# A change to a kernel

A Trainium2 kernel in Tile. Each change is traced through the code before it is run; then its result is given, and at the end why.

## The inputs

From the reference program:

~~~python
kernel_name = 'mk_decoder_preln_d4_seqx_r8_8d0b15'
~~~

The reference program's inputs, by name, type and shape:

~~~text
x: float32 [4, 256, 256]
ctx_1024: float32 [4, 256, 128]
fside_BxSx2_0: float32 [4, 256, 2]
L0_attn_W_qkv: float32 [768, 256]
L0_attn_W_out: float32 [256, 256]
L0_xattn_in_proj_w: float32 [256, 128]
L0_xattn_conv_w: float32 [256, 4]
L0_xattn_conv_b: float32 [256]
L0_xattn_x_proj_w: float32 [40, 256]
L0_xattn_dt_proj_w: float32 [256, 8]
L0_xattn_dt_proj_b: float32 [256]
L0_xattn_A_log: float32 [256, 16]
L0_xattn_D: float32 [256]
L0_ffn_gate_w: float32 [16, 256]
L0_ffn_w_gate: float32 [16, 176, 256]
L0_ffn_w_up: float32 [16, 176, 256]
L0_ffn_w_down: float32 [16, 256, 176]
L1_attn_wq: float32 [256, 256]
L1_attn_wk: float32 [256, 256]
L1_attn_wv: float32 [256, 256]
L1_attn_wo: float32 [256, 256]
L1_xattn_in_proj_w: float32 [256, 128]
L1_xattn_conv_w: float32 [256, 1, 4]
L1_xattn_conv_b: float32 [256]
L1_xattn_x_proj_w: float32 [40, 256]
L1_xattn_dt_proj_w: float32 [256, 8]
L1_xattn_dt_proj_b: float32 [256]
L1_xattn_A_log: float32 [256, 16]
L1_xattn_D: float32 [256]
L1_ffn_gate_w: float32 [1024, 256]
L1_ffn_up_w: float32 [1024, 256]
L1_ffn_down_w: float32 [256, 1024]
L2_attn_Wq: float32 [256, 256]
L2_attn_bq: float32 [256]
L2_attn_Wk: float32 [128, 256]
L2_attn_bk: float32 [128]
L2_attn_Wv: float32 [128, 256]
L2_attn_bv: float32 [128]
L2_attn_Wo: float32 [256, 256]
L2_attn_bo: float32 [256]
L2_attn_rand_matrix: float32 [8, 16]
L2_xattn_Wq: float32 [128, 128]
L2_xattn_bq: float32 [128]
L2_xattn_Wk: float32 [128, 128]
L2_xattn_bk: float32 [128]
L2_ffn_gate_w: float32 [8, 256]
L2_ffn_w_gate: float32 [8, 256, 176]
L2_ffn_w_up: float32 [8, 256, 176]
L2_ffn_w_down: float32 [8, 176, 256]
L2_ffn_sw_gate: float32 [256, 704]
L2_ffn_sw_up: float32 [256, 704]
L2_ffn_sw_down: float32 [704, 256]
L2_ffn_shared_gate_w: float32 [256, 1]
L3_attn_W_in: float32 [256, 256]
L3_attn_b_in: float32 [256]
L3_attn_W_decay: float32 [256, 256]
L3_attn_b_decay: float32 [256]
L3_attn_W_gate: float32 [256, 256]
L3_attn_b_gate: float32 [256]
L3_attn_W_out: float32 [256, 256]
L3_attn_b_out: float32 [256]
L3_attn_decay_bias: float32 [256]
L3_xattn_Wq: float32 [256, 256]
L3_xattn_Wkv: float32 [128, 512]
L3_xattn_Wout: float32 [256, 256]
L3_xattn_bout: float32 [256]
L3_ffn_gate_weight: float32 [64, 256]
L3_ffn_gate_up_proj: float32 [64, 192, 256]
L3_ffn_down_proj: float32 [64, 256, 96]
~~~

## The kernel

This version passes the check below. Parts that the changes do not touch are left out, as marked.

~~~python
from contextlib import ExitStack, contextmanager
import numpy as np
import concourse.bass as bass
from concourse import mybir
F32 = mybir.dt.float32
BF16 = mybir.dt.bfloat16
I32 = mybir.dt.int32
AF = mybir.ActivationFunctionType
ALU = mybir.AluOpType
AX = mybir.AxisListType
B, S, D = 4, 256, 256
T = B * S
P = 128
NT = T // P
KC = D // P
CTX = 128
NSTATE = 16
NEG = -1e30
ROUND = 12582912.0
TWO_PI_HI = 6.28125
TWO_PI_LO = 0.0019353071795864769
PI_IN = 3.1415925
FP8_ROUND = 1.5 * 2.0**20
RSQRT = 0x5F3759DF
CB, DTB, ALOG, DSKIP, NPAR = 0, 1, 2, 18, 19
COLS = {"bq": 0, "bk": 2, "xq": 3, "xk": 4, "b_in": 5, "b_decay": 7, "decay_bias": 9, "b_gate": 11}
NCOL = 13
MOE = {0: (16, 6, 448, 4, 176), 2: (8, 2, 324, 3, 176), 3: (64, 4, 128, 1, 96)}
AT_ONCE = {0: 1, 2: 1, 3: 4}
SLOTS = max(e * cap for e, _, cap, _, _ in MOE.values())
NOWHERE = 2.0**20
RANKS = 2048
BY_TOKEN = (2, 3)
# ... lines 34 to 68 left out
def _axial():
    f = np.float32
    freqs = f(10000.0) ** (-np.arange(2, dtype=f) / f(2))
    d = np.arange(P) // 8 % 8
    return ((d[None] // 4 == np.arange(2)[:, None]) * freqs[d % 4 // 2][None]).astype(f)
_CONST = {}
# ... lines 75 to 79 left out
NCONST = sum(n for _, n in _CONST.values())
NKEPT = _CONST["causal"][0]
def _k_major(w):
    return w.reshape(-1, P, w.shape[-1]).transpose(1, 0, 2)
def _heads_apart(w):
    return w.reshape(len(w), 2, 8, 16, -1).transpose(0, 1, 3, 2, 4).reshape(w.shape)
def _in_slots(w, hd, bias=None):
    n = 64 // hd
    out = np.zeros((n, P // n, 4, w.shape[-1]), w.dtype)
    out[:, :hd] = w.reshape(4, n, hd, -1).transpose(1, 2, 0, 3)
    if bias is not None:
        out[0, hd, 0] = bias
    return out.reshape(P, 4, -1)
def _cols(v):
    return v.reshape(-1, P).T
def _experts_in(gate, up):
    n = gate.shape[2]
    if n <= P:
        w = np.concatenate((gate, up), axis=2)
    else:
        gap = np.zeros(gate.shape[:2] + (64 - (n - P),), gate.dtype)
        w = np.concatenate((gate[:, :, :P], up[:, :, :P], gate[:, :, P:], gap, up[:, :, P:]), axis=2)
    return w.reshape(w.shape[0], KC, P, -1).transpose(2, 0, 1, 3)
def _experts_out(w):
    e, i, d = w.shape
    if i <= P:
        return w[:, :, None, :].transpose(1, 0, 2, 3)
    n = -(-i // P)
    w = np.concatenate((w, np.zeros((e, n * P - i, d), w.dtype)), axis=1)
    return w.reshape(e, n, P, d).transpose(2, 0, 1, 3)
def _ssm_par(q, pre):
    per = [q[pre + k].reshape(D, 1) for k in ("conv_b", "dt_proj_b")]
    per += [q[pre + "A_log"], q[pre + "D"].reshape(D, 1)]
    return _k_major(np.concatenate(per, axis=1))
# ... lines 114 to 176 left out
RESIDENT = ("router0", "Wk2", "Wv2", "feats2", "cols", "xWq2", "xWk2", "router2", "axial", "router3")
TURNS = (
# ... lines 179 to 183 left out
class Part:
    def __init__(self, sbuf, psum, banks, norms):
        self.sbuf, self.psum, self.norms = sbuf, psum, norms
        self.roles = {r: (k.split()[0], n) for k, n in banks.items() for r in k.split()}
    def tile(self, shape, dt, name, bufs=1, tag=None):
        return self.sbuf.tile(shape, dt, tag=tag or name, name=name, bufs=bufs)
    def f2(self, name, bufs=2, dt=F32):
        return self.tile([P, 2, S], dt, name, bufs)
    def sm(self, shape, name, dt=F32, bufs=2):
        return self.tile(shape, dt, name, bufs)
    def ps(self, role):
        tag, bufs = self.roles[role]
        return self.psum.tile([P, 512], F32, tag=tag, name=role, bufs=bufs)
class Decoder:
    def __init__(self, ctx, tc, dram, out):
        self.tc, self.nc, self.dram, self.out = tc, tc.nc, dram, out
        nc = self.nc
        pool = lambda name, bufs, **kw: ctx.enter_context(tc.tile_pool(name=name, bufs=bufs, **kw))
        self.keep = pool("keep", 1)
        self.scratch = pool("scratch", 1, space=bass.MemoryType.DRAM)
        self.n_evict = 0
        const = self.keep.tile([P, NKEPT], F32, tag="const", name="const")
        self.resets = self.keep.tile([P, KC, S], F32, tag="resets", name="resets")
        extra = self.resets.rearrange("p k s -> p (k s)")[:, : NCONST - NKEPT]
        self.c = {
            k: const[:, o : o + n] if o < NKEPT else extra[:, o - NKEPT : o - NKEPT + n]
            for k, (o, n) in _CONST.items()
        }
# ... lines 212 to 214 left out
        self.x = [self.keep.tile([P, 2, D], F32, tag=f"x{b}", name=f"x{b}") for b in range(B)]
        self.ctx = self.keep.tile([P, B, S + 3], F32, tag="ctx", name="ctx")
        nc.sync.dma_start(self.ctx, dram["ctx"])
    def load_rest(self):
# ... lines 219 to 230 left out
        for k, src in (("tri", "tri"), ("ident16", "ident"), ("mask0", "causal"), ("mask1", "causalT")):
            self.h[k] = self.keep.tile([P, P], BF16, tag=k, name=k)
            nc.vector.tensor_copy(self.h[k], self.c[src])
        self.h["ones"] = self.keep.tile([P, P], BF16, tag="ones16", name="ones16")
# ... lines 235 to 237 left out
    def load(self, k, pool=None):
        self.w[k] = (pool or self.keep).tile(list(self.dram[k].shape), F32, tag=k, name=k)
        self.nc.sync.dma_start(self.w[k], self.dram[k])
    def load_row(self, k, pool):
        n = self.dram[k].shape[1]
        self.w[k] = pool.tile([P, n], F32, tag=k, name=k)
        self.nc.sync.dma_start(self.w[k], self.dram[k].to_broadcast([P, n]))
    def late(self, k):
        self.w[k] = self.keep.tile([P, 4, D], F32, tag="wout", name=k)
        self.nc.sync.dma_start(self.w[k], self.dram[k])
    def weights(self, turn):
        for k in TURNS[turn]:
            w = self.keep.tile([P, 512], F32, tag="turns", name=k, bufs=6)
            self.w[k] = w.rearrange("p (k n) -> p k n", n=D) if k != "Wkv3" else w
            self.nc.sync.dma_start(self.w[k], self.dram[k])
    @contextmanager
    def part(self, name, side, banks, norms=2):
        pool = lambda kind, **kw: self.tc.tile_pool(name=name + kind, bufs=1, side=side, reuse_waits="tile", **kw)
        with pool("") as sbuf, pool("_ps", space=bass.MemoryType.PSUM) as psum:
            yield Part(sbuf, psum, banks, norms)
    def mm(self, out, lhsT, rhs, start=True, stop=True):
        return self.nc.tensor.matmul(out, lhsT, rhs, start=start, stop=stop).ins
    def copy(self, out, in_):
        self.n_evict += 1
        if self.n_evict % 4:
            self.nc.scalar.copy(out, in_)
        else:
            self.nc.vector.tensor_copy(out, in_)
    def rsqrt(self, pool, y, v, shape, name):
        nc = self.nc
        a = pool.sm(shape, f"{name}_a")
        nc.vector.tensor_scalar(y.bitcast(I32), v.bitcast(I32), -0.5, float(RSQRT), ALU.mult, ALU.add)
        for _ in range(3):
            nc.vector.tensor_mul(a, y, y)
            nc.vector.scalar_tensor_tensor(a, a, -0.5, v, ALU.mult, ALU.mult)
            nc.vector.scalar_tensor_tensor(y, a, 1.5, y, ALU.add, ALU.mult)
    def norms(self, pool, bs, name="h", tag=None):
        nc, n = self.nc, 2 * len(bs)
        sm = lambda k, shape: pool.sm([P] + shape, f"{name}_{k}")
        st, mv, var, rstd, shift = (
            sm(k, shape) for k, shape in (("st", [n, 6]), ("mv", [n, 2]), ("var", [n]), ("rstd", [n]), ("shift", [n]))
        )
        xs = [self.x[b][:, t, :] for b in bs for t in range(2)]
# ... lines 281 to 287 left out
        hs = [pool.tile([P, 2, D], F32, name, pool.norms, tag) for _ in bs]
# ... lines 289 to 293 left out
    def after(self, i, other):
        order = mybir.DependencyInfo(mybir.DependencyClass.NoSync, mybir.DependencyReason.DATA)
        self.tc.add_manual_dep(i, other.name, order, reason="it is needed sooner")
    def norm(self, pool, b, name="h"):
        return self.norms(pool, [b], name)[0]
    def turn(self, pool, src, name="hT", role="tp", banks=None):
        ps, dst = (banks or pool).ps(role), pool.f2(name)
        for k in range(KC):
            for t in range(2):
                o = k * S + t * P
                self.nc.tensor.transpose(ps[:, o : o + P], src[:, t, k * P : (k + 1) * P], self.ident)
        self.copy(dst, ps.rearrange("p (k s) -> p k s", k=2))
        return dst
    def project(self, pool, w, src, chunks=2):
        ps = pool.ps("pr").rearrange("p (m s) -> p m s", m=2)
        n = src.shape[1]
        for m in range(chunks):
            for k in range(n):
                self.mm(ps[:, m, :], w[:, k, m * P : (m + 1) * P], src[:, k, :], k == 0, k == n - 1)
        return ps[:, :chunks, :]
    def out_x(self, pool, b, lhs, rhs, scale=None, bias=None):
        nc = self.nc
        if bias is not None:
            nc.gpsimd.tensor_add(self.x[b], self.x[b], self.w[bias][:, None, :].to_broadcast([P, 2, D]))
        ps = pool.ps("ox")
        for t in range(2):
            o = ps[:, t * D : (t + 1) * D]
            for k, l in enumerate(lhs):
                self.mm(o, l[:, t * P : (t + 1) * P], rhs[:, k, :], k == 0, k == len(lhs) - 1)
        self.add_x(b, ps, scale)
    def add_x(self, b, ps, scale=None):
        xs = self.x[b].rearrange("p t d -> p (t d)")
        if scale is None:
            self.nc.vector.tensor_add(xs, xs, ps)
        else:
            self.nc.vector.scalar_tensor_tensor(xs, ps, scale, xs, ALU.mult, ALU.add)
    def col(self, name, i=0):
        c = COLS[name] + i
        return self.w["cols"][:, c : c + 1]
    def both(self, table):
        return table[:, None, :].to_broadcast([P, 2, S])
    def reduce_angle(self, out, src, tmp):
        nc = self.nc
        nc.vector.tensor_scalar(tmp, src, float(1 / (2 * np.pi)), ROUND, ALU.mult, ALU.add)
        nc.vector.tensor_scalar(tmp, tmp, ROUND, None, ALU.subtract)
        nc.vector.scalar_tensor_tensor(out, tmp, -TWO_PI_HI, src, ALU.mult, ALU.add)
        nc.vector.scalar_tensor_tensor(out, tmp, -TWO_PI_LO, out, ALU.mult, ALU.add)
        nc.vector.tensor_scalar(out, out, PI_IN, -PI_IN, ALU.min, ALU.max)
    def sin_cos(self, sin, cos, angle):
        nc = self.nc
        nc.scalar.activation(sin, angle, AF.Sin)
        nc.scalar.activation(cos, angle, AF.Sin, scale=0.5)
        nc.vector.tensor_mul(cos, cos, cos)
        nc.vector.tensor_scalar(cos, cos, -2.0, 1.0, ALU.mult, ALU.add)
    def attn0(self, pool, b):
        nc = self.nc
        hT = self.turn(pool, self.norm(pool, b))
        q, k, kv, ks, kvs = (pool.f2(n) for n in ("q0", "k0", "kv0", "ks0", "kvs0"))
        flat = lambda a: a.rearrange("p k s -> p (k s)")
        for dst, w in ((q, "w_q0"), (k, "w_k0")):
            ps = self.project(pool, self.w[w], hT)
# ... lines 355 to 369 left out
    def ssm(self, n, pool):
# ... lines 371 to 374 left out
        taps = pool.tile([P, 4, D], F32, tag="db", name="taps", bufs=4)
# ... lines 376 to 378 left out
        )
        a_neg = pool.sm([P, 2, NSTATE], "a_neg")
        nc.scalar.activation(a_neg, par[:, :, ALOG : ALOG + NSTATE], AF.Exp)
        nc.vector.tensor_scalar(a_neg, a_neg, -1.0, None, ALU.mult)
        decays = [pool.tile([P, 2, 512], F32, tag="da", name="da", bufs=3) for _ in range(3)]
        for da in decays:
            nc.gpsimd.memset(da.rearrange("p e (b s) -> p e b s", b=2)[:, :, :, 0:1], 0.0)
        col = lambda eh, c: par[:, eh, c : c + 1]
        return n, pool, col, taps, a_neg, decays
    def ssm_terms(self, n, pool, col, taps, a_neg, decays, nb):
        nc = self.nc
        xproj, dtw = (self.w[f"{k}{n}"] for k in ("xproj", "dtw"))
        big = lambda name, bufs: pool.tile([P, 2, 512], F32, tag=name, name=name, bufs=bufs)
# ... lines 392 to 405 left out
        xd = pool.tile([40, 512], F32, tag="xd", name="xd", bufs=1)
        nc.vector.tensor_copy(xd, ps[:40])
        bc = self.scratch.tile([40, 512], F32, tag=f"bc{n}{nb}", name=f"bc{n}{nb}")
# ... lines 409 to 424 left out
    def ssm_states(self, n, pool, col, taps, a_neg, decays, nb, terms, meanwhile=()):
        nc = self.nc
        u, delta, du, bc_rows = terms
        flat = lambda a: a.rearrange("p e s -> p (e s)")
        pairs = n == 1
        meanwhile = dict(meanwhile)
        acc = [pool.ps("y") for _ in range(2)]
        rows = bc_rows[8:40, :].rearrange("(c s) l -> s c l", c=2)
        seq = lambda a: a.rearrange("p (b s) -> p b s", b=2)[:, :, 1:]
        for s in range(NSTATE):
            if s in meanwhile:
                meanwhile[s]()
            bs, cs = (pool.tile([P, 512], F32, tag=k, name=k, bufs=n) for k, n in (("bs", 3), ("cs", 4)))
# ... lines 438 to 440 left out
            db = pool.tile([P, 2, 512], F32, tag="db", name="db", bufs=4)
            for eh in range(2):
                nc.scalar.activation(
                    seq(da[:, eh, :]), seq(delta[:, eh, :]), AF.Exp, scale=a_neg[:, eh, s : s + 1],
                )
            both = lambda a: a[:, None, :].to_broadcast([P, 2, 512])
            i = nc.gpsimd.tensor_tensor(db, du, both(bs), ALU.mult).ins
            if s < 4 and n == 1:
# ... lines 449 to 458 left out
        y = self.keep.tile([P, 2, 512], F32, tag="ssm_y", name="ssm_y", bufs=2)
# ... lines 460 to 462 left out
    def ssm_gate(self, pool, bs):
        gates = []
        for h in self.norms(pool, bs, "z", "h"):
            th = pool.f2("zt", 1)
            self.nc.scalar.activation(th, h, AF.Tanh, scale=0.5)
            self.nc.vector.scalar_tensor_tensor(h, th, 1.0, h, ALU.add, ALU.mult)
            gates.append(h)
        return gates
    def ssm_out(self, pool, b, z, y, banks=None):
        nc = self.nc
        nc.vector.tensor_tensor(z, y[:, :, b % 2 * S : (b % 2 + 1) * S], z, ALU.mult)
        ps = (banks or pool).ps("ox")
        for lh in range(2):
            for eh in range(2):
                o = lh * D + eh * P
                nc.tensor.transpose(ps[:, o : o + P], z[:, eh, lh * P : (lh + 1) * P], self.ident)
        self.add_x(b, ps, 0.5)
    def clear_slots(self):
        nc = self.nc
        self.xs = self.scratch.tile([SLOTS, D], F32, tag="xs", name="xs")
        self.ys = self.scratch.tile([SLOTS, D], F32, tag="ys", name="ys")
        self.fence = self.keep.tile([P, 1], F32, tag="fence", name="fence")
        zero = self.zero = self.keep.tile([P, D], F32, tag="zero", name="zero")
        nc.gpsimd.memset(zero, 0.0)
        rows = self.xs.rearrange("(c p b) d -> c p b d", c=4, p=P)
        n = rows.shape[2]
        self.cleared = [
            nc.sync.dma_start(rows[c], zero[:, None, :].to_broadcast([P, n, D])).ins for c in range(4)
        ]
    def moe(self, n):
        E = MOE[n][0]
        s = lambda name, shape, dt=F32: self.keep.tile([P] + shape, dt, tag=f"moe_{name}", name=f"{name}{n}")
        st = {
            "cw": s("cw", [NT, 64])[:, :, :E], "mask": s("mask", [NT, 64], BF16)[:, :, :E],
            "weight": s("weight", [NT, 8]), "row": s("row", [NT, 8], I32), "gate": s("gate", [NT]),
            "h": self.scratch.tile([B, S, D], F32, tag=f"h{n}", name=f"h{n}"),
            "sent": [[] for _ in range(MOE[n][1])], "routed": {},
        }
        if n in BY_TOKEN:
            st["wants"] = self.scratch.tile([E * MOE[n][2], 1], I32, tag=f"wants{n}", name=f"wants{n}")
            st["unset"] = self.nc.sync.dma_start(st["wants"], self.dram["unset"][: E * MOE[n][2]]).ins
            st["place"] = s("place", [NT, MOE[n][1]], I32)
            for j in range(MOE[n][1]):
                self.nc.vector.tensor_scalar(st["place"][:, :, j], self.c[f"first{n}"], float(j), None, ALU.add)
        return st
    def route(self, pool, n, bs, st, hs, hTs):
        nc, tc, c = self.nc, self.tc, self.c
        E, k, cap, blocks, _ = MOE[n]
        nt = 2 * len(bs)
        full = [P, nt, E]
        two = slice(2 * bs[0], 2 * bs[0] + nt)
        te = lambda name: pool.sm([P, nt, 64], name)[:, :, :E]
        w = self.w[f"router{n}"]
        ne = w.shape[2]
        lg = pool.ps("rt")[:, : nt * ne].rearrange("p (t e) -> p t e", t=nt)
        for t in range(nt):
            for kc in range(KC):
                tok = slice(t % 2 * P, (t % 2 + 1) * P)
                self.mm(lg[:, t, :], hTs[t // 2][:, kc, tok], w[:, kc, :], kc == 0, kc == KC - 1)
        if n == 2:
            gate = st["gate"][:, two]
            nc.scalar.activation(gate, lg[:, :, E], AF.Tanh, scale=0.5)
            nc.vector.tensor_scalar(gate, gate, 0.5, 0.5, ALU.mult, ALU.add)
        p, m, s = te("prob"), pool.sm([P, nt], "mx"), pool.sm([P, nt], "sum")
        nc.vector.tensor_reduce(m, lg[:, :, :E], AX.X, ALU.max)
        nc.vector.tensor_tensor(p, lg[:, :, :E], m[:, :, None].to_broadcast(full), ALU.subtract)
# ... lines 529 to 531 left out
        nc.vector.tensor_tensor(p, p, s[:, :, None].to_broadcast(full), ALU.mult)
        top, mask = pool.sm([P, nt, 8], "top"), te("chosen")
        for t in range(nt):
            nc.vector.max(top[:, t, :], p[:, t, :])
        nc.vector.memset(top[:, :, k:], -1.0)
        for t in range(nt):
            nc.vector.match_replace(mask[:, t, :], top[:, t, :], p[:, t, :], -2.0)
        nc.vector.tensor_scalar(mask, mask, -2.0, None, ALU.is_equal)
        cw, m16 = st["cw"][:, two, :], st["mask"]
        nc.vector.tensor_copy(m16[:, two, :], mask)
        nc.vector.tensor_mul(cw, p, mask)
        if n:
            nc.vector.tensor_reduce(s, top[:, :, :k], AX.X, ALU.add)
            if n == 3:
                nc.vector.tensor_scalar(s, s, 1e-12, None, ALU.max)
            nc.vector.reciprocal(s, s)
            nc.vector.tensor_mul(cw, cw, s[:, :, None].to_broadcast(full))
        rank = pool.ps("rk")[:, : nt * E].rearrange("p (t e) -> p t e", t=nt)
        for t in range(nt):
            at = two.start + t
            self.mm(rank[:, t, :], self.h["tri"], m16[:, at, :], True, at == 0)
            for u in range(at):
                st["ranked"] = self.mm(rank[:, t, :], self.h["ones"], m16[:, u, :], False, u == at - 1)
        key, have = te("key"), te("have")
        nc.vector.tensor_tensor(key, rank, c[f"key{n}"][:, None, :].to_broadcast(full), ALU.add)
        nc.vector.tensor_mul(key, key, mask)
        keys = pool.sm([P, nt, 8], "keys")
        for t in range(nt):
            nc.vector.max(keys[:, t, :], key[:, t, :])
        ints = lambda name: pool.sm([P, nt, 8], name, I32)
        pair, at, none, slot = (ints(name) for name in ("pair", "at", "none", "slot"))
        nc.vector.tensor_scalar(pair, keys, -1.0, None, ALU.add)
        nc.vector.tensor_scalar(at, pair, RANKS - 1, None, ALU.bitwise_and)
        nc.vector.tensor_scalar(slot, pair, RANKS.bit_length() - 1, None, ALU.arith_shift_right)
        nc.vector.tensor_scalar(none, at, float(cap), NOWHERE, ALU.is_ge, ALU.mult)
        if n in BY_TOKEN:
            cell = ints("cell")
            if blocks == 1:
                nc.vector.scalar_tensor_tensor(cell, at, float(E), slot, ALU.mult, ALU.add)
                nc.vector.tensor_add(cell, cell, none)
        nc.vector.scalar_tensor_tensor(slot, slot, float(cap - RANKS), pair, ALU.mult, ALU.add)
        row = st["row"][:, two, :]
        nc.vector.scalar_tensor_tensor(row, at, float(cap), slot, ALU.is_lt, ALU.mult)
        nc.vector.tensor_add(slot, slot, none)
        if n in BY_TOKEN and blocks > 1:
            cell = slot
        for b, h in zip(bs, hs):
            nc.sync.dma_start(st["h"][b].rearrange("(t p) d -> p t d", p=P), h)
        for t in range(nt):
            st["routed"][two.start + t] = hs[t // 2][:, t % 2, :], slot[:, t, :], n in BY_TOKEN and cell[:, t, :]
        nc.vector.scalar_tensor_tensor(have, rank, float(cap), mask, ALU.is_lt, ALU.mult)
        nc.vector.tensor_mul(have, have, cw)
        nc.vector.tensor_sub(cw, cw, have)
        eq = pool.sm([P, nt * k * E], "eqk", bufs=1).rearrange("p (t j e) -> p t j e", t=nt, j=k)
        shape = [P, nt, k, E]
        nc.vector.tensor_tensor(
            eq, key[:, :, None, :].to_broadcast(shape), keys[:, :, :k, None].to_broadcast(shape), ALU.is_equal
# ... lines 589 to 591 left out
    def send(self, n, st, groups):
        sync = mybir.DependencyInfo(mybir.DependencyClass.Sync, mybir.DependencyReason.DATA)
        tc, sent = self.tc, []
        for tiles, js in groups:
            fence = sent and self.nc.gpsimd.memset(self.fence, 0.0).ins
            for i in sent:
                self.after(fence, i)
            sent = []
            for j, t in ((j, t) for j in js for t in tiles):
                h, slot, _ = st["routed"][t]
                i = self.nc.gpsimd.indirect_dma_start(
                    self.xs[:, :], bass.IndirectOffsetOnAxis(slot[:, j : j + 1], 0), h, None,
                    bounds_check=SLOTS - 1, oob_is_err=False,
                ).ins
                tc.declare_no_dep(i, group=f"send{n}", reason="a slot is written once")
                tc.add_to_no_dep_group(f"send{n}", i)
                for z in self.cleared:
                    tc.add_manual_dep(i, z.name, sync, reason="rows are cleared first")
                if fence:
                    self.after(i, fence)
                sent.append(i)
                st["sent"][j].append(i)
    def send_places(self, n, st, tiles):
        sync = mybir.DependencyInfo(mybir.DependencyClass.Sync, mybir.DependencyReason.DATA)
        fence = self.nc.gpsimd.memset(self.fence, 0.0).ins
        for sent in st["sent"]:
            self.after(fence, sent[-1])
        for j, t in ((j, t) for j in range(MOE[n][1]) for t in tiles):
            i = self.nc.gpsimd.indirect_dma_start(
                st["wants"][:, :], bass.IndirectOffsetOnAxis(st["routed"][t][2][:, j : j + 1], 0),
                st["place"][:, t, j : j + 1], None, bounds_check=MOE[n][0] * MOE[n][2] - 1, oob_is_err=False,
            ).ins
            self.tc.declare_no_dep(i, group=f"places{n}", reason="a cell is written once")
            self.tc.add_to_no_dep_group(f"places{n}", i)
            self.tc.add_manual_dep(i, st["unset"].name, sync, reason="cells are unset first")
            self.after(i, fence)
    def overflow(self, pool, n, st):
        nc = self.nc
        E, _, cap, _, _ = MOE[n]
        count = pool.ps("rk")[:, :E]
        for t in range(NT):
            self.mm(count, self.h["ones"], st["mask"][:, t, :], t == 0, t == NT - 1)
        most, st["over"] = pool.sm([P, 1], "most"), pool.sm([P, 1], "over", I32)
        nc.vector.tensor_reduce(most, count, AX.X, ALU.max)
        nc.vector.tensor_scalar(st["over"], most, float(cap), None, ALU.is_gt)
    def expert_weights(self, pool, n, e, count):
        nc = self.nc
        win, wout = self.dram[f"moe_in{n}"], self.dram[f"moe_out{n}"]
        w1, w2 = (
            pool.tile([P, AT_ONCE[n]] + list(w.shape[2:]), F32, tag=k, name=k, bufs=2 if n == 3 else 3)
            for k, w in (("w1", win), ("w2", wout))
        )
        rows = wout.shape[0]
        nc.sync.dma_start(w1[:, :count], win[:, bass.ds(e, count)])
        nc.sync.dma_start(w2[:rows, :count], wout[:, bass.ds(e, count)])
        return w1, w2
    def gate_up(self, pool, w1, inner, src, n, silu):
# ... lines 649 to 654 left out
        for rows, at, width, up_at in parts:
            g = pool.ps("gu")
            if up_at:
                for k in range(KC):
                    self.mm(g[:width, :n], w1[:, k, at : at + width], src[k], k == 0, k == KC - 1)
                g, u = g[:rows, :n], g[up_at : up_at + rows, :n]
            else:
                if 2 * n <= 512:
                    g, u = g[:width, :n], g[:width, n : 2 * n]
                else:
                    g, u = g[:width, :n], pool.ps("gu")[:width, :n]
                for ps, o in ((g, at), (u, at + width)):
# ... lines 667 to 670 left out
    def silu_mul(self, pool, g, u, rows, n, silu):
        nc = self.nc
        sg, act = (pool.tile([P, n], F32, tag=k, name=k, bufs=m)[:rows] for k, m in (("sg", 2), ("act", 4)))
        if silu:
            nc.scalar.activation(sg, g, AF.Silu)
        else:
            nc.scalar.activation(sg, g, AF.Tanh, scale=0.5)
            nc.vector.scalar_tensor_tensor(sg, sg, 1.0, g, ALU.add, ALU.mult)
        nc.vector.tensor_mul(act, sg, u)
        return act
    def down(self, out, acts, w2, at, m):
        for c, (rows, act) in enumerate(acts):
            self.mm(out, act[:, at : at + m], w2[:rows, c, :], c == 0, c == len(acts) - 1)
# ... lines 684 to 700 left out
    def experts(self, n, st, pool, silu=True):
        nc, tc = self.nc, self.tc
        E, k, cap, blocks, inner = MOE[n]
        m = cap // blocks
        if n in BY_TOKEN:
            wants = pool.tile([m, E, blocks], I32, "wants")
            order = "(p e b) u -> p e (b u)" if blocks == 1 else "(e p b) u -> p e (b u)"
            nc.gpsimd.dma_start(wants, st["wants"].rearrange(order, e=E, b=blocks))
        sync = mybir.DependencyInfo(mybir.DependencyClass.Sync, mybir.DependencyReason.DATA)
        for e in range(E):
            if e % AT_ONCE[n] == 0:
                w1, w2 = self.expert_weights(pool, n, e, AT_ONCE[n])
            rows = lambda a: a[e * cap : (e + 1) * cap, :].rearrange("(p b) d -> p b d", b=blocks)
            xg = pool.tile([m, blocks, D], F32, tag="xg", name="xg", bufs=4 if n == 3 else 2)
            i = nc.sync.dma_start(xg, rows(self.xs)).ins
            rows_of = [s for j in range(k) if k - 1 - j <= e <= E - 1 - j for s in st["sent"][j]]
            tc.declare_no_dep(i, group=f"send{n}", keep=rows_of, reason="others go to other experts")
            for s in rows_of:
                tc.add_manual_dep(i, s.name, sync, reason="rows are there")
            src = pool.tile([P, KC, cap], F32, tag="xT", name="xT", bufs=2)
            if KC * cap <= 512:
                tp = pool.ps("xT")[:, : KC * cap].rearrange("p (k s) -> p k s", k=KC)
                tps = [tp[:, kc, :] for kc in range(KC)]
            else:
                tps = [pool.ps("xT")[:, :cap] for _ in range(KC)]
            for kc in range(KC):
                for b in range(blocks):
                    nc.tensor.transpose(
                        tps[kc][:, b * m : (b + 1) * m], xg[:, b, kc * P : (kc + 1) * P], self.ident[:m, :m]
                    )
                if KC * cap > 512:
                    self.copy(src[:, kc, :], tps[kc])
            if KC * cap <= 512:
                self.copy(src, tp)
            acts = self.gate_up(pool, w1[:, e % AT_ONCE[n]], inner, [src[:, k, :] for k in range(KC)], cap, silu)
            y = pool.tile([m, blocks, D], F32, tag="y", name="y", bufs={0: 2, 2: 3, 3: 6}[n])
            for b in range(0, blocks, 2):
                ps = pool.ps("eo")
                two = min(2, blocks - b)
                for j in range(two):
                    self.down(ps[:m, j * D : (j + 1) * D], acts, w2[:, e % AT_ONCE[n]], (b + j) * m, m)
                self.copy(y[:, b : b + two, :], ps[:m, : two * D].rearrange("p (b d) -> p b d", d=D))
            if n not in BY_TOKEN:
                nc.sync.dma_start(rows(self.ys), y)
                continue
            for b in range(blocks):
                i = nc.gpsimd.indirect_dma_start(
                    self.ys[:, :], bass.IndirectOffsetOnAxis(wants[:, e, b : b + 1], 0), y[:, b, :], None,
                    bounds_check=T * k - 1, oob_is_err=False,
                ).ins
                tc.declare_no_dep(i, group=f"results{n}", reason="a result has one place")
                tc.add_to_no_dep_group(f"results{n}", i)
    def fall_back(self, n, st, pool, then=lambda: None):
        some = self.nc.values_load(st["over"][0:1, 0:1], min_val=0, max_val=1)
        with self.tc.If(some > 0):
            self.every_expert(n, st, pool)
            then()
    def collect(self, n, bs, st, pool, tags, bufs):
        nc = self.nc
        E, k, cap, _, _ = MOE[n]
        if n in BY_TOKEN:
            for b, t in ((b, t) for b in bs for t in range(2)):
                g = pool.tile([P, k, D], F32, tag=tags[0], name="yg", bufs=bufs)
                first = (b * S + t * P) * k
                nc.sync.dma_start(g, self.ys[first : first + P * k, :].rearrange("(p j) d -> p j d", j=k))
                xt = self.x[b][:, t, :]
                ws = [st["weight"][:, 2 * b + t, j : j + 1] for j in range(k)]
                if t == 0:
                    for j, w in enumerate(ws):
                        nc.vector.scalar_tensor_tensor(xt, g[:, j, :], w, xt, ALU.mult, ALU.add)
                    continue
                ps = pool.ps("eo")[:, :D]
                for j, w in enumerate(ws):
                    on = pool.tile([P, P], F32, "diagonal", 4 * k)
                    nc.scalar.activation(on, self.ident, AF.Copy, scale=w)
                    self.mm(ps, on, g[:, j, :], j == 0, j == k - 1)
                nc.vector.tensor_add(xt, xt, ps)
            return
        places = [(j, b, t) for j in reversed(range(k)) for b in bs for t in range(2)]
        for i, (j, b, t) in enumerate(places):
            g = pool.tile([P, D], F32, tag=tags[i % len(tags)], name="yg", bufs=bufs)
            ys = self.ys[: (E - j) * cap, :]
            nc.gpsimd.indirect_dma_start(
                g, None, ys, bass.IndirectOffsetOnAxis(st["row"][:, 2 * b + t, j : j + 1], 0)
            )
            xt, w = self.x[b][:, t, :], st["weight"][:, 2 * b + t, j : j + 1]
            nc.vector.scalar_tensor_tensor(xt, g, w, xt, ALU.mult, ALU.add)
    def shared_expert(self, pool, b, hT, gate, w1, w2):
        nc = self.nc
        acts = []
        for c in range(6):
            g = pool.ps("sg").rearrange("p (i s) -> p i s", i=2)
            o = c * P if c < 5 else 1280
            for i in range(2 if c < 5 else 1):
                for k in range(KC):
                    at = o + i * 640
                    self.mm(g[:, i, :], w1[:, k, at : at + P], hT[:, k, :], k == 0, k == KC - 1)
            rows = P if c < 5 else 64
            gu = (g[:, 0, :], g[:, 1, :]) if c < 5 else (g[:64, 0, :], g[64:128, 0, :])
            sg = pool.tile([P, S], F32, tag="ssg", name="ssg", bufs=2)[:rows]
            act = pool.tile([P, S], F32, tag="sact", name="sact", bufs=8)[:rows]
            nc.scalar.activation(sg, gu[0], AF.Silu)
            nc.vector.tensor_mul(act, sg, gu[1])
            acts.append((rows, act))
        for t in range(2):
            ps = pool.ps("so")[:, :D]
            self.down(ps, acts, w2, t * P, P)
            xt = self.x[b][:, t, :]
            nc.vector.scalar_tensor_tensor(xt, ps, gate[:, t : t + 1], xt, ALU.mult, ALU.add)
    def rotated(self, pool, raw, swap, cos, sin):
        nc = self.nc
        n = raw.shape[1]
        dst = pool.f2("rotated", 2 if self.c["half"] is swap else 1)[:, :n, :]
        ps, tmp = pool.ps("pr").rearrange("p (m s) -> p m s", m=2)[:, :n, :], pool.f2("rot", 1)[:, :n, :]
        for m in range(n):
            self.mm(ps[:, m, :], swap, raw[:, m, :])
        nc.vector.tensor_tensor(tmp, ps, sin, ALU.mult)
        nc.gpsimd.tensor_tensor(dst, raw, cos, ALU.mult)
        nc.vector.tensor_add(dst, dst, tmp)
        return dst
    SLOTS_OF = {
# ... lines 822 to 824 left out
    def stacks(self, name, hd):
        shape = [16 // hd, 6, hd, 8, 2, S]
        return [self.scratch.tile(shape, BF16, tag=f"{name}{b}", name=f"{name}{b}") for b in range(B)]
    def split(self, pool, raw, cos, sin):
        nc = self.nc
        r = self.rotated(pool, raw, self.c["swap"], cos, sin)
        parts = pool.tile([P, 3, 2, S], BF16, "parts", 2)
        nc.scalar.copy(parts[:, 0], r)
        nc.vector.tensor_sub(r, r, parts[:, 0])
        nc.scalar.copy(parts[:, 1], r)
        nc.vector.tensor_sub(parts[:, 2], r, parts[:, 1])
        return parts
    def stack(self, which, parts, dst):
        n = dst.shape[0]
        for g, slots in enumerate(self.SLOTS_OF[which]):
            for j in range(n):
                to = dst[j, slots].rearrange("i d c m t -> (d c) i (m t)")
                src = parts[j * (P // n) : (j + 1) * (P // n), g].rearrange("p m t -> p (m t)")
                self.nc.sync.dma_start(to, src[:, None, :].to_broadcast(list(to.shape)))
    def values(self, pool, hd, i):
        nc = self.nc
        nh, n = D // hd, 16 // hd
        v = pool.tile([P, 2, nh // n, n, 32], F32, tag="values", name=f"values{i}", bufs=2)
        nc.vector.memset(v, 0.0)
        for j in range(n):
            nc.gpsimd.memset(v[:, :, :, j, 16 * j + hd : 16 * j + hd + 1], 1.0)
        return v
    def put_values(self, values, v, hd, kt):
        n = 16 // hd
        v = v.rearrange("p (h j d) -> p h j d", j=n, d=hd)
        for j in range(n):
            self.copy(values[:, kt, :, j, 16 * j : 16 * j + hd], v[:, :, j, :])
    def attend(self, pool, hd, causal, qs, ks, prepare, v_of, w_out):
# ... lines 858 to 860 left out
        scale = float(np.float32(1) / np.sqrt(np.float32(hd)))
        width = 3 * P if causal else 2 * S
        ones = pool.tile([3 * n, S], BF16, "ones", 1)
        nc.vector.memset(ones, 1.0)
        qk = []
        for i in range(4):
            q = pool.tile([P, C, n, S], BF16, tag="qstack", name=f"q{i}", bufs=4)
            k = pool.tile([P, C, S], BF16, tag="kstack", name=f"k{i}", bufs=4)
# ... lines 869 to 877 left out
        negs = [self.scratch.tile([3, C * n, S], BF16, tag=f"neg{hd}{u}", name=f"neg{u}") for u in range(units)]
        largests = {}
        def put(b):
            for kt in range(2):
                self.put_values(values[b % 2], v_of(b, kt), hd, kt)
        def load(u):
            half = lambda a: a[u // 2].rearrange("j i d c m t -> (j i d) c m t")[:, :, u % 2]
            q, k = qk[u % 4]
            nc.sync.dma_start(k[:rows], half(ks))
            for i in range(n):
                at = slice(i * 6 * hd, (i + 1) * 6 * hd)
                nc.sync.dma_start(q[at, :, i, :], half(qs)[at])
            largests[u] = pool.tile([P, C * n, 3 if causal else 2], F32, tag="neg", name="neg", bufs=3)
        def blocks(out, q, k, which):
            for o, (left, right) in enumerate(((0, 0), (1, 0), (1, 1)) if which == 0 else ((0, 0), (0, 1), (1, 1))):
                cols = slice(o * P, (o + 1) * P)
                if o != 1:
                    self.mm(out[:, cols], self.h["ident16"], self.h[f"mask{which}"], True, False)
                left, right = (slice(i * P, (i + 1) * P) for i in (left, right))
                a, b = (q, k) if which == 0 else (k, q)
                self.mm(out[:, cols], a[:, left], b[:, right], o == 1, True)
        def largest(u, c, i):
            q, k = (a[:rows, c] for a in qk[u % 4])
            q = q[:, i, :]
            s = pool.ps("st")
            if causal:
                blocks(s, q, k, 0)
            else:
                for qt in range(2):
                    self.mm(s[:, qt * S : (qt + 1) * S], q[:, qt * P : (qt + 1) * P], k)
            nc.vector.tensor_reduce(
                largests[u][:, c * n + i, :], s[:, :width].rearrange("p (q k) -> p q k", k=P if causal else S),
                AX.X, ALU.max, negate=True,
            )
        def shift(u):
# ... lines 913 to 918 left out
            parts = pool.tile([C * n, 3, S], BF16, "negparts", 1)
            rest = pool.tile([C * n, S], F32, "negrest", 1)
# ... lines 921 to 930 left out
        def weights(u, c, kt):
            q, k = (a[:last, c] for a in qk[u % 4])
            s = pool.ps("st")
            if causal:
                blocks(s, q[:, 0, :], k, 1)
            else:
                self.mm(s, k[:, kt * P : (kt + 1) * P], q.rearrange("p i t -> p (i t)"))
            e = pool.tile([P, width], F32, tag="att_e", name="att_e", bufs=6)
            nc.scalar.activation(e, s[:, :width], AF.Exp, scale=scale)
            return e
        def divide(out):
            ns = 4 * n
            by_q = pool.ps("pr")[:, : 8 * ns].rearrange("p (i h) -> p i h", h=ns)
            r = pool.tile([P, 8, ns], F32, tag="att_r", name="att_r", bufs=2)
# ... lines 945 to 947 left out
            for half in range(2):
                rows, ps = pool.tile([P, 4, P], F32, tag="att_rb", name="att_rb", bufs=2), pool.ps("pr")
# ... lines 950 to 957 left out
        def finish(b, out):
            divide(out)
            self.out_x(pool, b, [out[:, s, :] for s in range(4)], w_out)
# ... lines 961 to 971 left out
        before = None
        for u in range(units):
# ... lines 974 to 978 left out
            if u % 2 == 0:
                out = pool.tile([P, 4, S], F32, tag="att_o", name="att_o", bufs=2)
            acc = pool.ps("acc")
            for s in range(2):
                o = acc[:, s * S : (s + 1) * S]
                chunks = range(4 * s, 4 * s + 4)
                for half in range(n):
# ... lines 986 to 990 left out
                    if causal:
                        sums = [(0, 0, slice(0, S), 0), (1, 0, slice(S, 3 * P), P)]
                    else:
                        sums = [(half, i, slice(i * S, (i + 1) * S), 0) for i in range(n)]
                    for a, (kt, i, cols, q0) in enumerate(sums):
# ... lines 996 to 1014 left out
        def prepare(b):
            hT = self.turn(pool, self.norm(pool, b))
            hTs[b] = hT
            for w, dst in (("wq1", qs), ("wk1", ks)):
                raw = pool.f2("raw")
                self.nc.scalar.copy(raw, self.project(pool, self.w[w], hT))
                self.stack(w[1], self.split(pool, raw, cos, sin), dst[b])
        def v_of(b, kt):
            ps = pool.ps("pr")[:, :D]
            for k in range(KC):
                self.mm(ps, hTs[b][:, k, kt * P : (kt + 1) * P], self.w["wv1"][:, k, :], k == 0, k == KC - 1)
            return ps
        self.attend(pool, 16, True, qs, ks, prepare, v_of, self.w["wo1"])
    def quantize(self, pool, dst, src, tmp, tail, floor=1e-30, body=None):
        nc = self.nc
        nb = src.shape[1] // 32
        three = lambda a: a.rearrange("p (b i) -> p b i", i=32)
        body = body or nc.gpsimd
        full = [P, nb, 32]
        sc, rs = (pool.sm([P, 32], f"q{k}")[:, :nb] for k in ("sc", "rs"))
        nc.vector.tensor_reduce(sc, three(src), AX.X, ALU.max, apply_absolute_value=True)
        nc.vector.tensor_scalar(sc, sc, float(np.float32(1 / 448)), floor, ALU.mult, ALU.max)
        nc.vector.reciprocal(rs, sc)
        body.tensor_tensor(three(dst), three(src), rs[:, :, None].to_broadcast(full), ALU.mult)
        nc.vector.tensor_scalar(
            tmp.bitcast(I32), dst.bitcast(I32), 0x7F800000, None, ALU.bitwise_and
        )
        nc.vector.tensor_scalar(tmp, tmp, 2.0**-6, FP8_ROUND, ALU.max, ALU.mult)
# ... lines 1043 to 1045 left out
    def ffn1_weights(self, pool):
        nc = self.nc
        wT = {}
        for name in ("gate_w1", "up_w1", "down_w1"):
            rows = self.dram[name].rearrange("p a b -> p (a b)")
            turned = pool.tile([P, 2 * T], F32, tag=name, name=name)
            for g in range(4):
                raw, tmp = (pool.tile([P, 512], F32, tag=k, name=k, bufs=n) for k, n in (("act1", 4), ("qtmp", 2)))
# ... lines 1054 to 1057 left out
                if name == "down_w1":
# ... lines 1059 to 1062 left out
                    self.copy(dst[:, g % 2 * 4 : g % 2 * 4 + 4, at], ps.rearrange("p (c o) -> p c o", c=4))
                else:
                    for k in range(2):
                        for j in range(2):
# ... lines 1067 to 1077 left out
    def ffn1_input(self, pool, b):
        flat = lambda a: a.rearrange("p t d -> p (t d)")
        h, hq = self.norm(pool, b), pool.f2("hq", 1)
        self.quantize(pool, flat(hq), flat(h), flat(pool.f2("hqtmp", 1)), self.nc.vector)
        return hq
    def ffn1(self, pool, banks, b, t, hT, gate, up, down):
        nc = self.nc
        half = lambda name, bufs: pool.tile([P, 512], F32, tag=name, name=name, bufs=bufs)
# ... lines 1086 to 1108 left out
    def attn2(self, pool, b):
        nc, c = self.nc, self.c
        hT = self.turn(pool, self.norm(pool, b))
        tile = lambda name, n, bufs=2: pool.tile([P, n], F32, tag=name, name=name, bufs=bufs)
# ... lines 1113 to 1124 left out
        ang, tmp = (tile(k, 2 * 192).rearrange("p (t h f) -> p t h f", h=24, f=8) for k in ("ang", "angt"))
        ss, rn = pool.sm([P, 2, 24], "ss"), pool.sm([P, 2, 24], "rn")
        v = tile("v2", D).rearrange("p (t d) -> p t d", t=2)
        toks = [slice(t * P, (t + 1) * P) for t in range(2)]
# ... lines 1129 to 1141 left out
        self.rsqrt(pool, rn, ss, [P, 2, 24], "rn")
        flat = lambda a: a.rearrange("p t h f -> p (t h f)")
        th = lambda a: a.rearrange("p t h f -> p (t h) f")
        rb = rn.rearrange("p t h -> p (t h)")[:, :, None].to_broadcast([P, 48, 8])
        nc.vector.tensor_tensor(th(ang), th(ang), rb, ALU.mult)
        self.reduce_angle(flat(ang), flat(ang), flat(tmp))
        heads = self.scratch.tile([16, S, 16], F32, tag=f"heads{b}", name=f"heads{b}")
        big = lambda: tile("pr2", T, 4)
        diffs = [big() for _ in range(2)]
        for t, pr in enumerate(diffs):
# ... lines 1152 to 1157 left out
        for t, pr in enumerate(diffs):
            on = tile("on2", D)
            att = pool.sm([P, 16, 8], "att")
            nc.vector.tensor_reduce(att, pr.rearrange("p (h g f) -> p h g f", h=16, f=8), AX.X, ALU.add)
            nc.vector.tensor_scalar(att, att, -0.25, 1.0, ALU.mult, ALU.add)
# ... lines 1163 to 1178 left out
        on = pool.f2("rows2")
# ... lines 1180 to 1183 left out
    def xattn2_weights(self, pool, b):
# ... lines 1185 to 1192 left out
        for qt in range(2):
            self.mm(s[:, qt, :], qk[:, 0, qt * P : (qt + 1) * P], qk[:, 1, :])
        neg, den = pool.sm([P, 2], "neg2"), pool.sm([P, 2], "den2")
        nc.vector.tensor_reduce(neg, s, AX.X, ALU.max, negate=True)
        e = pool.f2("att2x", 1)
# ... lines 1198 to 1206 left out
        eT = pool.tile([P, 2, S], F32, tag="eT", name="eT", bufs=B)
# ... lines 1208 to 1213 left out
    def xattn2(self, pool, b, eT):
        hT = self.turn(pool, self.norm(pool, b, "hx"), "hxT", "onT")
        self.out_x(pool, b, [hT[:, k, :] for k in range(KC)], eT)
    def attn3(self, pool, b):
        nc = self.nc
        hT = self.turn(pool, self.norm(pool, b))
        dec, gate, inp = (pool.f2(k) for k in ("dec3", "gate3", "inp3"))
        flat = lambda a: a.rearrange("p k s -> p (k s)")
        for dst, w, bias in ((dec, "W_decay3", 2), (gate, "W_gate3", 4), (inp, "W_in3", 0)):
            ps = self.project(pool, self.w[w], hT)
            for m in range(2):
# ... lines 1225 to 1227 left out
                if w == "W_in3":
                    v = pool.tile([P, S], F32, tag="v3", name="v3", bufs=2)
                    nc.scalar.activation(v, ps[:, m, :], AF.Identity, bias=self.col("b_in", m))
                    nc.vector.scalar_tensor_tensor(dst[:, m, :], dst[:, m, :], 1.0, v, ALU.add, ALU.mult)
        rest, st = pool.f2("rest3"), pool.f2("st3")
# ... lines 1233 to 1240 left out
    def attn3_biases(self):
        nc = self.nc
        self.half3 = self.keep.tile([P, 6], F32, tag="half3", name="half3")
        c = lambda k: self.w["cols"][:, COLS[k] : COLS[k] + 2]
        nc.vector.tensor_copy(self.half3[:, 0:2], c("b_in"))
        nc.vector.tensor_add(self.half3[:, 2:4], c("b_decay"), c("decay_bias"))
        nc.vector.tensor_copy(self.half3[:, 4:6], c("b_gate"))
        nc.vector.tensor_scalar(self.half3, self.half3, 0.5, None, ALU.mult)
    def axial_tables(self, keep, pool):
        nc = self.nc
        pos, ang, tmp = (pool.tile([P, T], F32, tag=f"ax_{k}", name=k) for k in ("pos", "ang", "tmp"))
        sin, cos = (keep.tile([P, T], F32, tag=f"ax_{k}", name=k) for k in ("sin", "cos"))
# ... lines 1253 to 1269 left out
        def prepare(b):
            hT, raw = self.turn(pool, self.norm(pool, b)), pool.f2("raw")
            self.nc.scalar.copy(raw, self.project(pool, self.w["Wq3"], hT))
            self.stack("q", self.split(pool, raw, cos[b], sin[b]), qs[b])
        def v_of(b, kt):
            ps = pool.ps("pr")[:, :D]
            self.mm(ps, self.ctx[:, b, 3 + kt * P : 3 + (kt + 1) * P], wkv[:, 0, D:])
            return ps
        self.attend(pool, 8, False, qs, ks, prepare, v_of, self.w["Wout3"])
    def routes(self, pool, n, st):
        for b in range(B):
            h = self.norm(pool, b)
            self.route(pool, n, [b], st, [h], [self.turn(pool, h)])
            self.send(n, st, [((2 * b, 2 * b + 1), (3, 2, 1, 0))])
            self.send_places(n, st, (2 * b, 2 * b + 1))
        self.overflow(pool, n, st)
    def run(self):
        nc = self.nc
        batches = range(B)
        with self.part("ssm", "right", {"pre": 1, "y": 2}) as ps:
            with self.part("attn0", "left", {"tp": 1, "pr": 3, "ox": 1}) as p:
                s0 = self.ssm(0, ps)
                self.load_rest()
                self.clear_slots()
                one = lambda b: lambda: self.attn0(p, b)
                terms = [self.ssm_terms(*s0, nb) for nb in range(2)]
                ys = [
# ... lines 1297 to 1319 left out
        with ExitStack() as right, self.part("ffn1", "right", {"gu": 2, "o1 aqT tp ox wT": 1}) as p2:
# ... lines 1321 to 1327 left out
            def ffn1_in(b, banks):
                z, = self.ssm_gate(p2, [b])
                self.ssm_out(p2, b, z, ys[b // 2], banks)
                turned[b] = self.turn(p2, self.ffn1_input(p2, b), banks=banks)
            for b, t in ((0, None), (0, 0), (0, 1), (1, None), (1, 0), (1, 1), (2, None), (3, None), (2, 0), (2, 1), (3, 0), (3, 1)):
                if t is None:
                    ffn1_in(b, more if b > 1 else p2)
                else:
                    self.ffn1(p2, (more if b > 1 else p2, more if False else p2), b, t, turned[b], *w)
            with self.part("attn2", "left", {"pr tp": 1, "feat qx": 1, "ox onT": 1}) as p1:
                for k in ("bv", "bo"):
                    self.load_row(k, p1)
                self.load("turn2", p1)
                eTs = [self.xattn2_weights(p1, b) for b in batches]
                for b in batches:
                    self.attn2(p1, b)
                    self.xattn2(p1, b, eTs[b])
        with self.part("ffn2", "right", {"tp rt rk": 1, "sg": 1, "so": 1}) as p2:
            w1 = p2.tile([P, KC, 1408], F32, "sw1")
            w2 = p2.tile([P, 6, D], F32, "sw2")
            nc.sync.dma_start(w1, self.dram["shared_in2"])
            nc.sync.dma_start(w2, self.dram["shared_out2"])
            self.weights(3)
            st = self.moe(2)
            for b in batches:
                h = self.norm(p2, b)
                hT = self.turn(p2, h)
                self.route(p2, 2, [b], st, [h], [hT])
                self.send(2, st, [((2 * b, 2 * b + 1), (1, 0))])
                self.send_places(2, st, (2 * b, 2 * b + 1))
                self.shared_expert(p2, b, hT, st["gate"][:, 2 * b : 2 * b + 2], w1, w2)
            self.overflow(p2, 2, st)
        with self.part("experts2", "left", {"xT tp": 2, "gu": 4, "eo": 2}) as p:
            self.experts(2, st, p)
            self.collect(2, batches, st, p, ("yg",), 4)
            self.fall_back(2, st, p)
        with self.part("xattn3", "left", {"pr tp": 1, "st": 3, "acc negT ox": 1}, norms=1) as p:
            with self.part("axial", "right", {"pr": 2}) as p3:
                tables = self.axial_tables(p, p3)
            with self.part("attn3", "right", {"pr tp": 2, "ox": 1}) as p3:
                self.load_row("b_out", p3)
                self.attn3_biases()
                for b in batches:
                    self.attn3(p3, b)
            self.xattn3(p, tables)
            with self.part("routes3", "right", {"tp": 1, "rt": 1, "rk": 1}) as p3:
                st = self.moe(3)
                self.routes(p3, 3, st)
        with self.part("experts3", "left", {"xT tp": 2, "gu": 3, "eo": 3}) as p:
            self.experts(3, st, p)
            out = self.out.rearrange("b (t p) d -> b p t d", p=P)
            give = lambda b: nc.sync.dma_start(out[b], self.x[b])
            for b in batches:
                self.collect(3, [b], st, p, ("yg",), 8)
                give(b)
            self.fall_back(3, st, p, lambda: [give(b) for b in batches])
def kernel(**inputs):
    import concourse.bacc as bacc
# ... lines 1386 to 1389 left out
    for name, a in _layout({k: np.asarray(v) for k, v in inputs.items()}).items():
        arrays[f"in_{name}"] = a
        handle = nc.dram_tensor(f"in_{name}", a.shape, mybir.dt.from_np(a.dtype), kind="ExternalInput")
        dram[name] = handle.ap()
    out = nc.dram_tensor("out", (B, S, D), F32, kind="ExternalOutput").ap()
# ... lines 1395 to 1399 left out
~~~

## The check

Each version is built for the chip and then run in the instruction-level simulator with its race detector on. The run must end, and the outputs must be finite and agree with the reference within bounds. A version can fail by a data race, a semaphore race, a deadlock, NaN or inf, wrong values, a read of memory that it has not written, or a refusal by the build. The simulator fills memory that was never written with NaN and refuses most reads of bytes that still belong to an earlier tile. Tile gives a tile its slot at its first write; tiles of one tag take their slots in the order in which the code first writes them, while other ready work may be reordered; a deadlock over slots is found when the kernel is built.

## Change 1, to the kernel above

~~~diff
--- before.py
+++ after.py
@@ -1354,9 +1354,9 @@
                 hT = self.turn(p2, h)
                 self.route(p2, 2, [b], st, [h], [hT])
                 self.send(2, st, [((2 * b, 2 * b + 1), (1, 0))])
-                self.send_places(2, st, (2 * b, 2 * b + 1))
                 self.shared_expert(p2, b, hT, st["gate"][:, 2 * b : 2 * b + 2], w1, w2)
             self.overflow(p2, 2, st)
+            self.send_places(2, st, range(8))
         with self.part("experts2", "left", {"xT tp": 2, "gu": 4, "eo": 2}) as p:
             self.experts(2, st, p)
             self.collect(2, batches, st, p, ("yg",), 4)
~~~

### Trace

1. The diff has two hunks lines, both in the ffn2 part of `run`.
 - Removed from the batch loop: `self.send_places(2, st, (2 * b, 2 * b + 1))`. It touches `self.fence`, the DRAM tile `wants2`, `st["place"]` and the index columns in `st["routed"][t][2]`.
 - Added after `self.overflow(p2, 2, st)`: one call `self.send_places(2, st, range(8))`, with the same buffers for all eight token tiles, still inside the `with self.part("ffn2", ...)` block.

2. Indices and shapes of the added call. `NT = T // P` = 1024 / 128 = 8, so `range(8)` names tiles 0 to 7. `route` fills `st["routed"][two.start + t]` with `two.start` = 0, 2, 4, 6, so all eight keys exist by then. `MOE[2] = (8, 2, 324, 3, 176)` gives k = 2, so the call issues 16 indirect DMAs, the same number as four calls of 4. `st["place"]` is a `keep` tile of [P, 8, 2], and `st["place"][:, t, j : j + 1]` is in range. The operands are the ones the four earlier calls used, on the same GpSimd queue. Nothing changes in legality.

3. Consumers of `wants2`. `experts(2, ...)` reads it with `nc.gpsimd.dma_start(wants, st["wants"].rearrange(order, e=E, b=blocks))`, written in the code after the moved call. The writes still precede that read in program order, and each depends on `st["unset"]` by `add_manual_dep(..., sync, ...)`. Closed by those lines.

4. Which tile holds the index columns? In `route`, `ints = lambda name: pool.sm([P, nt, 8], name, I32)`, and `sm` has `bufs=2`, so tag "slot" has two slots in the p2 pool. For n = 2, `blocks` = 3, so the branch `if n in BY_TOKEN and blocks > 1: cell = slot` applies. Thus `st["routed"][t][2]` is `slot[:, t, :]`, a view of a tile in that two-slot ring and not a copy in `keep`.

5. Running the batches by hand, with S_b the "slot" tile of batch b:
 - b = 0: S_0 is first written by `nc.vector.tensor_scalar(slot, pair, ...)` and takes slot 0. `send` reads it for tiles 0 and 1.
 - b = 1: S_1 takes slot 1. `send` reads it for tiles 2 and 3.
 - b = 2: S_2's first write needs a freed slot, and so needs every reader of S_0 (or of S_1) to be done.
 - b = 3: S_3 needs a second freed slot.
 Before the change, the readers of S_0 were the `send` and the `send_places` of batch 0, both written ahead of batch 2. After the change, S_0's readers include the late DMAs for t = 0 and 1, and S_1's include those for t = 2 and 3.

6. Could the late DMAs be scheduled early, since the scheduler may move ready work ahead? Their index data for t = 0 is ready after batch 0. However, `send_places` ends each DMA with `self.after(i, fence)`, and the fence has `for sent in st["sent"]: self.after(fence, sent[-1])`. When the call is made, `st["sent"][0][-1]` and `st["sent"][1][-1]` are the sends of t = 7, from batch 3. These are NoSync edges, but they still order the instructions.

7. Following the edges: S_2's first write waits for the release of S_0 or S_1. That release waits for `send_places` DMAs. Each of those waits for the fence memset. The fence waits for the batch 3 sends. Those read S_3 through `bass.IndirectOffsetOnAxis(slot[:, j : j + 1], 0)`. S_3 is first written after S_2, as tiles of one tag are. S_2 waits for the start of the chain. The cycle closes, and no early move can break it.

8. Could the read instead find S_2's bytes in slot 0, giving wrong values or a stale read? That would need the slot to be handed on before S_0's last reader. A release depends on all accessors, the late ones included, so the slot is withheld instead.

9. Other tiles kept longer: the `h` views in `routed` are read only by `send`, which stayed in place, and `send_places` takes only element [2]. `overflow` uses `st["mask"]` in `keep` and the "rk" bank, untouched. The part for n = 3 calls `routes`, which is unchanged. Left-out lines of `route` (529 to 531 and 589 to 591) do not alter `slot`'s tag or `bufs`.

10. Weighing: a single fault was found, certain on every schedule. Four live "slot" tiles are needed with two buffers, and their releasing readers sit behind a fence that needs the fourth. The forecast is a deadlock over slots, found when the kernel is built.

Verdict before the run: it deadlocks (chance of passing: 3 in 100).

### Result

The version deadlocked.

~~~text
DeadlockException: Deadlock detected!
Tile place3_10893 (needed by I-10894, InstTensorScalarPtr from kernel.py::506) is waiting for a slot of tag 'moe_place' of pool 'keep' (bufs=1); all of that tag's slots are held by place2_7051.
Tile w1_8000 (needed by I-8002, InstDMACopy from kernel.py::645) is waiting for a slot of tag 'w1' (without tag= or offset=, a tile's tag is its name) of pool 'experts2' (bufs=3); all of that tag's slots are held by w1_7838, w1_7892, w1_7946.
Tile w2_8001 (needed by I-8003, InstDMACopy from kernel.py::646) is waiting for a slot of tag 'w2' (without tag= or offset=, a tile's tag is its name) of pool 'experts2' (bufs=3); all of that tag's slots are held by w2_7839, w2_7893, w2_7947.
Tile slot_7485 (needed by I-7488, InstTensorScalarPtr from kernel.py::565) is waiting for a slot of tag 'slot' (without tag= or offset=, a tile's tag is its name) of pool 'ffn2' (bufs=2); all of that tag's slots are held by slot_7129, slot_7305.
If the tiles on a line above must be live at the same time, raise bufs= for their tag or give some of them another tag.
  line 1395, in kernel: with tile.TileContext(nc, schedule_with_timeline_sim=True) as tc, ExitStack() as ctx:
~~~

## Trying a fix

Step 7 found this cycle. The message's `slot_7485` is the third "slot" tile of pool `ffn2`, refused because `slot_7129` and `slot_7305` hold both of its `bufs=2`. A repair must supply four live "slot" tiles when `n == 2`. The `place3`, `w1` and `w2` lines are waits of later code behind that stall.

~~~diff
--- before.py
+++ after.py
@@ -560,5 +560,6 @@
             nc.vector.max(keys[:, t, :], key[:, t, :])
         ints = lambda name: pool.sm([P, nt, 8], name, I32)
-        pair, at, none, slot = (ints(name) for name in ("pair", "at", "none", "slot"))
+        pair, at, none = (ints(name) for name in ("pair", "at", "none"))
+        slot = pool.sm([P, nt, 8], "slot", I32, B if n == 2 else 2)
         nc.vector.tensor_scalar(pair, keys, -1.0, None, ALU.add)
         nc.vector.tensor_scalar(at, pair, RANKS - 1, None, ALU.bitwise_and)
~~~

Four batches make four "slot" tiles, so none waits for the late DMAs, and the fence can follow the batch 3 sends. The other index tiles die within `route`, and "mask" and "place" lie in `keep`. The new cost is two tiles of 2 * 8 * 4 = 64 bytes a partition, 128 bytes in `ffn2` before padding. That pool's space total rests partly on left-out lines, the main risk, but the increase is small. Chance of passing: 92 in 100.

The patched version passed the check.

The run confirms that four "slot" buffers for `n == 2` end the deadlock, and that the space in `ffn2`, which the forecast rested partly on left-out lines, suffices; the patched version was not run on a chip. The try says that a repair must supply four live "slot" tiles; that holds only while the late call reads those tiles and its fence follows the batch 3 sends. Index columns copied into a `keep` tile, for one, would not need them. The patch cures the fault and adds no order. It keeps the single late `send_places` call whole and gives up only the room of two small tiles. `routes` still sends places per batch, so it needs no mending.

## Why change 1 failed

The rule that decides the case is Tile's: a slot is handed on only when every accessor of the tile in it is done, and an instruction that reads through a view stored in `routed` is an accessor of the tile behind it. Storing the view holds nothing by itself. The code supplies the count and the fence. Before the change, each batch's `send_places` was written before the next batch's `route`, and its fence named only sends of batches already routed, so two slots were enough.

On a chip. The build stops while the instructions are being ordered, so no program exists and nothing reaches a chip.

The trace in hindsight. The forecast of a deadlock was right. Steps 4 to 7 decided it: the `slot` view kept in `routed`, two buffers, four batches, and the fence that depends on batch 3's sends. The message also bears out step 8: the slot is withheld, not handed on early. The patched version passed with the buffer count as the only thing altered, which supports step 10's count of four live tiles. Step 5 gives `send` and `send_places` as the readers of S_0 before the change and leaves out the Vector instructions of `route` that read it, such as the one that writes `row`; they are no part of the cycle. The trace did not name the `moe_place`, `w1` and `w2` waits that the message also lists. Step 1 speaks of "two hunks lines", but the diff is one hunk with one line removed and one added.

To carry over. When a consumer is moved out of a batch loop, check which per-batch pool tiles its stored views still name, count them against that tag's `bufs`, and see whether an order edge keeps the consumer behind a later batch that needs one of the slots it holds.
